# A change to a kernel

A Trainium2 kernel in Tile. Each change is traced through the code before it is run; then its result is given, and at the end why.

## The inputs

From the reference program:

~~~python
kernel_name = 'mk_adj_preln_d2_adj_512_c6f238'
~~~

The reference program's inputs, by name, type and shape:

~~~text
x: float32 [64, 256, 512]
adj: bool [64, 256, 256]
L0_gnn_map_w: float32 [512, 512]
L0_gnn_map_b: float32 [512]
L0_gnn_q_w: float32 [512, 512]
L0_gnn_q_b: float32 [512]
L0_gnn_k_w: float32 [512, 512]
L0_gnn_k_b: float32 [512]
L0_gnn_gcn_map_w: float32 [512, 512]
L0_gnn_gcn_map_b: float32 [512]
L0_gnn_gcn_W: float32 [64, 64]
L1_gnn_Wq: float32 [512, 256]
L1_gnn_Wk: float32 [512, 256]
L1_gnn_Wv: float32 [512, 256]
L1_gnn_Wo: float32 [256, 512]
L1_gnn_bo: float32 [512]
~~~

## The kernel

This version passes the check below. Parts that the changes do not touch are left out, as marked.

~~~python
from contextlib import ExitStack
import concourse.bass as bass
import concourse.tile as tile
from concourse import mybir
from concourse.masks import make_identity
from concourse._compat import with_exitstack
F32 = mybir.dt.float32
BF16 = mybir.dt.bfloat16
I32 = mybir.dt.int32
U8 = mybir.dt.uint8
U16 = mybir.dt.uint16
AF = mybir.ActivationFunctionType
ALU = mybir.AluOpType
AX = mybir.AxisListType
BIG = 2.0 ** 100
LN_EPS = 1e-5
COS_EPS = 1e-8
THRESHOLD = 0.1
SUM_MAX = 2.0 ** 60
class Weights:
    BLOCKS = ((0, 0), (1, 0), (1, 1), (0, 1))
    def __init__(self, nc, const, a):
        P, D, DH = 128, a["x"].shape[2], 64
        self.nc, self.const, self.a = nc, const, a
        self.ident = const.tile([P, P], F32, name="ident")
        make_identity(nc, self.ident)
        self.gt = const.tile([P, P], F32, name="gt")
# ... lines 28 to 30 left out
        self.gb = const.tile([P, D // P], F32, name="gb")
        nc.scalar.dma_start(out=self.gb, in_=a["gcn_map_b"].rearrange("(c p) -> p c", p=P))
        self.ident_b = const.tile([P, P], BF16, name="ident_b")
        nc.vector.tensor_copy(self.ident_b, self.ident)
        self.below = const.tile([P, 1], F32, name="below")
        nc.vector.memset(self.below, -THRESHOLD)
        self.ones = const.tile([P, DH], F32, name="ones")
        nc.vector.memset(self.ones, 1.0)
        self.blk32 = const.tile([P, 32], F32, name="blk32")
# ... lines 40 to 42 left out
        self.two = const.tile([P, 2, 32], F32, name="two")
# ... lines 44 to 46 left out
        self.wc = const.tile([P, 7, D // P // 2, D // 2], F32, name="wc")
        self.bc = const.tile([P, D], F32, name="bc")
    def load_w(self, key, name):
        ap = self.a[key]
        t = self.const.tile([128, ap.shape[0] // 128, ap.shape[1]], F32, name=name)
        self.nc.sync.dma_start(out=t, in_=ap.rearrange("(c p) f -> p c f", p=128))
        return t
    def load_seven(self, keys, name):
        aps = [self.a[k] for k in (keys if isinstance(keys, tuple) else (keys, keys))]
        half = aps[0].shape[0] // 2
        t = self.const.tile([128, 7, half // 128, half], F32, name=name)
        for n, (i, j) in enumerate(self.BLOCKS):
            f = 0 if isinstance(keys, tuple) else j * half
            block = aps[j][i * half:(i + 1) * half, f:f + half]
            self.nc.sync.dma_start(out=t[:, n], in_=block.rearrange("(c p) f -> p c f", p=128))
        return t
    def finish_seven(self, t):
        sub = self.nc.vector.tensor_sub
        sub(t[:, 5], t[:, 2], t[:, 3])
        sub(t[:, 3], t[:, 3], t[:, 0])
        sub(t[:, 4], t[:, 2], t[:, 3])
        sub(t[:, 6], t[:, 1], t[:, 4])
    def load_b(self, key, name):
        ap = self.a[key]
        t = self.const.tile([128, ap.shape[0] // 128], F32, name=name)
        self.nc.scalar.dma_start(out=t, in_=ap.rearrange("(c p) -> p c", p=128))
        return t
    def load_map(self):
        self.wm, self.bm = self.load_seven("map_wT", "wm"), self.load_b("map_b", "bm")
    def load_scores(self):
        self.wq, self.bq = self.load_seven("q_wT", "wq"), self.load_b("q_b", "bq")
        self.wk, self.bk = self.load_seven("k_wT", "wk"), self.load_b("k_b", "bk")
    def load_rest(self):
        self.wv1 = self.load_w("Wv", "wv1")
        self.wqk1 = self.load_seven(("Wq", "Wk"), "wqk1")
        self.wo1 = self.load_w("Wo", "wo1")
        bo = self.a["bo"]
        self.bo_b = self.const.tile([128, bo.shape[0]], F32, name="bo_b")
        self.nc.sync.dma_start(out=self.bo_b, in_=bass.AP(tensor=bo.tensor, offset=bo.offset,
                                                            ap=[[0, 128], [1, bo.shape[0]]]))
    def load_folded(self, gws):
        gw = self.a["gcn_map_w"].rearrange("(c p) f -> p c f", p=128)
        for k, t in enumerate(gws):
            self.nc.sync.dma_start(out=t, in_=gw[:, 2 * k:2 * k + 2, :])
    def fold(self, gws, bank, put):
        nc, P = self.nc, 128
        NKC = self.gb.shape[1]
        for c in range(NKC):
            p = bank(f"p_wc{c}", [P, NKC * P])
            for k in range(NKC):
                nc.tensor.matmul(p[:, k * P:(k + 1) * P], gws[k // 2][:, k % 2, c * P:(c + 1) * P], self.gt,
                                 start=True, stop=True)
            put(c, p)
    def fold_bias(self, gbb, bank):
        nc, P = self.nc, 128
        NKC = self.gb.shape[1]
        nc.vector.tensor_copy(gbb, self.gb[:, :, None].to_broadcast([P, NKC, P]))
        p = bank("p_bc", [P, NKC * P])
        for k in range(NKC):
            nc.tensor.matmul(p[:, k * P:(k + 1) * P], gbb[:, k, :], self.gt, start=True, stop=True)
        nc.vector.tensor_copy(self.bc, p)
    def put_seven(self, c, p):
        i, k = divmod(c, self.wc.shape[2])
        half = self.wc.shape[3]
        for j in range(2):
            self.nc.scalar.copy(self.wc[:, self.BLOCKS.index((i, j)), k, :], p[:, j * half:(j + 1) * half])
@with_exitstack
def fast_path(ctx, tc, a, w, chk, out):
    nc = tc.nc
    x, adj = a["x"], a["adj"]
    B, S, D = x.shape
    P, DH = 128, 64
    H0, NKC = D // DH, D // P
    INNER = a["Wq"].shape[1]
    H1, NIC = INNER // DH, INNER // P
    NT = S // P
    SCALE = DH ** -0.5
    io = ctx.enter_context(tc.tile_pool(name="io", bufs=4))
    sb2 = ctx.enter_context(tc.tile_pool(name="sb2", bufs=2))
    sb1 = ctx.enter_context(tc.tile_pool(name="sb1", bufs=1))
    small = ctx.enter_context(tc.tile_pool(name="small", bufs=4))
    dram = ctx.enter_context(tc.tile_pool(name="dram", bufs=2, space=bass.MemoryType.DRAM))
    ring = ctx.enter_context(tc.tile_pool(name="ring", bufs=8, space=bass.MemoryType.PSUM))
    x_t = x.rearrange("b (t p) d -> b p t d", p=P)
    adj_t = adj.rearrange("b (t p) c -> b p t c", p=P)
    out_t = out.rearrange("b (t p) d -> b p t d", p=P)
    def bank(name, shape=(P, 2, S), dtype=F32):
        return ring.tile(list(shape), dtype, tag="bank", name=name)
    class Graph:
        pass
    def load(i):
        g = Graph()
        g.i, g.last, g.e, g.d, g.far = i, i == B - 1, {}, {}, {}
        g.xs = io.tile([P, NT, D], F32, tag="xs", name=f"xs{i}")
        nc.sync.dma_start(out=g.xs, in_=x_t[i])
        g.ad = io.tile([P, NT, S], U8, tag="ad", name=f"ad{i}", bufs=3)
        nc.sync.dma_start(out=g.ad, in_=adj_t[i])
        return g
    def moments(g, tag):
        st = small.tile([P, NT, 6], F32, tag="st", name=f"st{tag}")
        g.mv = small.tile([P, NT, 2], F32, tag="mv", name=f"mv{tag}")
        for t in range(NT):
            nc.vector.bn_stats(st[:, t, :], g.xs[:, t, :])
            nc.vector.bn_aggr(g.mv[:, t, :], st[:, t, :])
        g.rs = small.tile([P, NT], F32, tag="rs", name=f"rs{tag}")
        nc.vector.tensor_scalar_add(g.rs, g.mv[:, :, 1], LN_EPS)
    def deviations(g):
        nc.scalar.activation(g.rs, g.rs, AF.Sqrt)
        nc.vector.reciprocal(g.rs, g.rs)
    def normalized(g, tag):
        g.xn = []
        for t in range(NT):
            xn = sb2.tile([P, D], F32, tag="xn", name=f"xn{tag}_{t}")
            nc.vector.tensor_scalar(xn, g.xs[:, t, :], g.mv[:, t, 0:1], g.rs[:, t:t + 1],
                                    op0=ALU.subtract, op1=ALU.mult)
            g.xn.append(xn)
    def turned(g, tag, home):
        hT = sb1.tile([P, NKC, S], F32, tag=home, name=f"hT{tag}")
        for t, xn in enumerate(g.xn):
            p = bank(f"p_t{tag}_{t}", [P, NKC, P])
            for c in range(NKC):
                nc.tensor.transpose(p[:, c, :], xn[:, c * P:(c + 1) * P], w.ident)
            nc.scalar.activation(hT[:, :, t * P:(t + 1) * P], p, AF.Relu)
        return hT
    def shifts(g, tag):
        deviations(g)
        g.shift = small.tile([P, NT], F32, tag="shift", name=f"shift{tag}")
        nc.vector.scalar_tensor_tensor(g.shift, g.mv[:, :, 0], -1.0, g.rs, op0=ALU.mult, op1=ALU.mult)
        g.flat = sb1.tile([P, NT, 2, D], U16, tag="kT", name=f"flat{tag}")
        g.turn = sb1.tile([P, 2, NKC, S], U16, tag="nT", name=f"turn{tag}")
    def sent(g, tag, t):
        xn = sb2.tile([P, D], F32, tag="xn", name=f"xn{tag}_{t}")
        nc.scalar.activation(xn, g.xs[:, t, :], AF.Relu, bias=g.shift[:, t:t + 1], scale=g.rs[:, t:t + 1])
        bits = xn.bitcast(U16).rearrange("p (d k) -> p k d", k=2)
        for k in range(2):
            nc.scalar.copy(g.flat[:, t, k, :], bits[:, k, :])
            nc.sync.dma_start_transpose(out=g.turn[:, k, :, t * P:(t + 1) * P], in_=g.flat[:, t, k, :])
    def joined(g, tag):
        g.hT = sb1.tile([P, NKC, S], F32, tag="hT", name=f"hT{tag}")
        g.bits = g.hT.bitcast(U16).rearrange("p c (q k) -> p k c q", k=2)
    def join(g, k):
        nc.scalar.copy(g.bits[:, k], g.turn[:, k])
    HC = NKC // 2
    def left_factors(src, tag, name):
        a = [src[:, HC * k:HC * (k + 1), t * P:(t + 1) * P] for t in range(2) for k in range(2)]
        ss = sb1.tile([P, 4, HC, P], F32, tag=tag, name=f"{tag}{name}")
        nc.gpsimd.tensor_add(ss[:, 0], a[2], a[3])
        nc.gpsimd.tensor_sub(ss[:, 1], ss[:, 0], a[0])
        nc.gpsimd.tensor_sub(ss[:, 2], a[0], a[2])
        nc.gpsimd.tensor_sub(ss[:, 3], a[1], ss[:, 1])
        return a + [ss[:, k] for k in range(4)]
    def seven_products(left, wt, bias, dst, name, tokens_first=False):
        a11, a12, a21, a22, s1, s2, s3, s4 = left
        opened = set()
        def product(p, region, block, src):
            for c in range(HC):
                if tokens_first:
                    nc.tensor.matmul(region, src[:, c, :], wt[:, block, c, :],
                                     start=p not in opened, stop=True, skip_group_check=True)
                    opened.add(p)
                    continue
                for f in range(HC):
                    nc.tensor.matmul(region[:, f, :], wt[:, block, c, f * P:(f + 1) * P], src[:, c, :],
                                     start=p not in opened, stop=True, skip_group_check=True)
                    opened.add(p)
        shape = [P, HC * P] if tokens_first else [P, HC, P]
        def biased(region, features, what):
            t = sb2.tile(shape, F32, tag=f"u{what}", name=f"u{what}{name}")
            if bias is None:
                nc.scalar.copy(t, region)
                return t
            if tokens_first:
                nc.vector.tensor_add(t, region, bias[:, features * HC * P:(features + 1) * HC * P])
                return t
            for f in range(HC):
                m = HC * features + f
                nc.scalar.activation(t[:, f, :], region[:, f, :], AF.Identity, bias=bias[:, m:m + 1])
            return t
        def out(tokens, features, x, y):
            if tokens_first:
                d = dst[:, tokens, HC * P * features:HC * P * (features + 1)]
            else:
                d = dst[:, HC * features:HC * (features + 1), tokens * P:(tokens + 1) * P]
            nc.vector.tensor_add(d, x, y)
        p24 = bank(f"{name}_24", [P, 2] + shape[1:])
        product("24", p24[:, 0], 1, a12)
        if tokens_first:
            yield
        product("24", p24[:, 1], 6, a22)
        p2 = biased(p24[:, 0], 0, 2)
        p4 = biased(p24[:, 1], 0, 4)
        yield
        pz = bank(f"{name}_z", shape)
        product("z", pz, 0, a11)
        out(0, 0, pz, p2)
        p53 = bank(f"{name}_53", [P, 2] + shape[1:])
        product("53", p53[:, 0], 3, s1)
        product("53", p53[:, 1], 2, s4)
        p5 = biased(p53[:, 0], 1, 5)
        yield
        product("z", pz, 4, s2)
        u4 = sb1.tile(shape, F32, tag="uu", name=f"uu{name}")
        nc.vector.tensor_add(u4, pz, p5)
        out(0, 1, p53[:, 1], u4)
        yield
        product("z", pz, 5, s3)
        out(1, 1, pz, p5)
        out(1, 0, pz, p4)
        yield
    def edges(g):
        adb = sb1.tile([P, NT, S], BF16, tag="adb", name=f"adb{g.i}")
        nc.gpsimd.tensor_scalar(adb, g.ad, -1.0, 1.0, op0=ALU.mult, op1=ALU.add)
        g.keep = small.tile([P, NT], F32, tag="keep", name=f"keep{g.i}")
        nc.gpsimd.tensor_copy(g.keep, adb[:, :, 0])
        g.mask = sb2.tile([P, NT, S], BF16, tag="mask", name=f"mask{g.i}", bufs=3)
        for t in range(NT):
            nc.sync.dma_start_transpose(out=g.mask[:, :, t * P:(t + 1) * P], in_=adb[:, t, :])
    def mapped(g):
        g.mT = sb1.tile([P, NKC, S], F32, tag="mT", name=f"mT{g.i}")
        return seven_products(g.left_h, w.wm, w.bm, g.mT, f"p_m{g.i}")
    def squares(g):
        g.sq = sb1.tile([P, NKC, S], F32, tag="wide", name=f"sq{g.i}")
        for n in range(2):
            c = slice(2 * n, 2 * n + 2)
            nc.scalar.activation(g.sq[:, c, :], g.mT[:, c, :], AF.Square)
    def halved(g):
        g.left_m = left_factors(g.mT, "sm", g.i)
    def messages(g):
        g.sem = sb2.tile([P, NT, D], F32, tag="sem", name=f"sem{g.i}")
        return seven_products(g.left_h, w.wc, w.bc, g.sem, f"p_s{g.i}", tokens_first=True)
    def norms(g):
        p = bank(f"p_n{g.i}", [P, S])
        for c in range(NKC):
            nc.tensor.matmul(p[32 * c:32 * (c + 1), :], w.blk32, g.sq[:, c, :], start=True, stop=True)
        return p
    def lengths(g, p):
        g.rn = sb1.tile([P, S], F32, tag="rn", name=f"rn{g.i}")
        nc.vector.tensor_scalar_max(g.rn, p, COS_EPS * COS_EPS)
    def by_head(rows, step, dst, name):
        n = P // step
        by = dram.tile([n // 2, 2, S], F32, tag=f"by{step}", name=f"by_{name}")
        nc.sync.dma_start(out=by.rearrange("c s q -> (c s) q"), in_=rows[::step, :])
        for s in range(2):
            nc.sync.dma_start(out=dst[s * DH:(s + 1) * DH], in_=by[None, :, s, :].to_broadcast([DH, n // 2, S]))
    def spread(g):
        g.nT = sb1.tile([P, NKC, S], F32, tag="nT", name=f"nT{g.i}")
        by_head(g.rn, 16, g.nT, f"rn{g.i}")
    def units(g):
        nc.vector.tensor_mul(g.nT, g.nT, g.mT)
    def queries(g):
        g.qT = sb1.tile([P, NKC, S], F32, tag="qT", name=f"qT{g.i}")
        return seven_products(g.left_m, w.wq, w.bq, g.qT, f"p_q{g.i}")
    def keys(g):
        g.kT = sb1.tile([P, NKC, S], F32, tag="kT", name=f"kT{g.i}")
        return seven_products(g.left_m, w.wk, w.bk, g.kT, f"p_k{g.i}")
    def products(rows, cols, c, name):
        ps = [bank(f"{name}_{s}", [P, NT, S]) for s in range(2)]
        for j in range(NT):
            for s in range(2):
                h = slice(s * DH, (s + 1) * DH)
                nc.tensor.matmul(ps[s][:, j, :], rows[h, c, j * P:(j + 1) * P], cols[h, c, :], start=True, stop=True)
        return ps
    def exps(ps, name):
        e = sb2.tile([P, 2, NT * S], F32, tag="e", name=f"e{name}", bufs=6)
        for s, p in enumerate(ps):
            nc.scalar.activation(e[:, s, :], p.rearrange("p j q -> p (j q)"), AF.Exp, scale=SCALE)
        return e
    def masked(e, mask, edges):
        m = mask.rearrange("p j q -> p (j q)")[:, None, :].to_broadcast([P, 2, NT * S])
        if edges:
            nc.vector.scalar_tensor_tensor(e, m, 0.5, e, op0=ALU.is_lt, op1=ALU.mult)
        else:
            nc.vector.tensor_mul(e, e, m)
    def halves(e, name):
        d = sb2.tile([P, 2, S], F32, tag="d", name=f"d{name}", bufs=6)
        nc.gpsimd.tensor_add(d, e[:, :, :S], e[:, :, S:])
        return d
    def weighed(av, n, vs, q, h0):
        for j in range(NT):
            for s in range(2):
                nc.tensor.matmul(av[s * DH:(s + 1) * DH, n, :], vs[:, j, (h0 + s) * DH:(h0 + s + 1) * DH],
                                 q[:, s, j * S:(j + 1) * S], start=(j == 0), stop=(j == NT - 1))
    def cosines(g, c):
        ps = [bank(f"co{g.i}_{c}_{s}", [P, NT, S]) for s in range(2)]
        for j in range(NT):
            for s in range(2):
                h = slice(s * DH, (s + 1) * DH)
                nc.tensor.matmul(ps[s][:, j, j * P:], g.nT[h, c, j * P:(j + 1) * P], g.nT[h, c, j * P:],
                                 start=(j == 0), stop=True, skip_group_check=True)
        return ps
    def far_off(g, c, co):
        up = sb2.tile([P, 2, P], BF16, tag="up", name=f"up{g.i}_{c}", bufs=4)
        for s, p in enumerate(co):
            nc.scalar.activation(up[:, s, :], p[:, 0, P:], AF.Relu, bias=w.below)
            for lo, hi in ((0, S), (S + P, 2 * S)):
                e = g.e[c][:, s, lo:hi]
                nc.vector.scalar_tensor_tensor(e, p.rearrange("p j q -> p (j q)")[:, lo:hi], THRESHOLD, e,
                                               op0=ALU.is_gt, op1=ALU.mult)
        g.far[c] = sb2.tile([P, 2, P], BF16, tag="far", name=f"far{g.i}_{c}", bufs=4)
        nc.sync.dma_start_transpose(out=g.far[c], in_=up.rearrange("p s q -> p (s q)"))
    def far_added(g, c):
        if not g.last:
            nc.gpsimd.tensor_add(g.d[c], g.d[c], g.e[c][:, :, :S])
    def far_back(g, c):
        e = g.e[c][:, :, S:S + P]
        nc.vector.scalar_tensor_tensor(e, g.far[c], 0.0, e, op0=ALU.is_gt, op1=ALU.mult)
        if not g.last:
            nc.gpsimd.tensor_add(g.d[c], g.d[c], g.e[c][:, :, S:])
    def values(g, n):
        av = bank(f"av{g.i}_{n}")
        for c in (2 * n, 2 * n + 1):
            weighed(av, c - 2 * n, g.sem, g.e[c], 2 * c)
        nc.scalar.activation(g.avs[:, 2 * n:2 * n + 2, :], av, AF.Relu)
    def sums(g):
        sm = bank(f"sm{g.i}", [P, S])
        for n in range(2):
            for m in range(1 + NT if g.last else 1):
                for k in range(4):
                    c, s = 2 * n + k // 2, k % 2
                    part = g.e[c][:, s, (m - 1) * S:m * S] if m else g.d[c][:, s, :]
                    nc.tensor.matmul(sm[32 * k:32 * (k + 1), :], w.two[:, n, :], part, start=(n == 0 and m == 0),
                                     stop=(n == 1 and m == (NT if g.last else 0)))
        nc.scalar.activation(g.sms, sm, AF.Copy, accum_out=chk[:, g.i, 0:1])
    def sums_back(g):
        rt = bank(f"rt{g.i}", [P, NT, P])
        for t in range(NT):
            nc.tensor.transpose(rt[:, t, :], g.sms[:, t * P:(t + 1) * P], w.ident)
        r = small.tile([P, NT, 2, 4], F32, tag="r", name=f"r{g.i}", bufs=2)
        nc.vector.reciprocal(r, rt.rearrange("p t (k n) -> p t n k", n=32)[:, :, :2, :])
        rc = small.tile([P, NT, 2, 4], F32, tag="rc", name=f"rc{g.i}", bufs=2)
        nc.scalar.activation(rc, r, AF.Copy, accum_out=chk[:, g.i, 1:2])
        g.rk = small.tile([P, NT, H0], F32, tag="rk", name=f"rk{g.i}", bufs=2)
        for t in range(NT):
            nc.vector.tensor_scalar_mul(g.rk[:, t, :], r[:, t].rearrange("p n k -> p (n k)"), g.keep[:, t:t + 1])
    def heads_back(g):
        for t in range(NT):
            p = bank(f"p_l{g.i}_{t}", [P, NKC, P])
            for c in range(NKC):
                nc.tensor.transpose(p[:, c, :], g.avs[:, c, t * P:(t + 1) * P], w.ident)
            o = sb2.tile([P, H0, DH], F32, tag="xn", name=f"o{g.i}_{t}")
            nc.vector.tensor_mul(o, p.rearrange("p c (h d) -> p (c h) d", d=DH),
                                 g.rk[:, t, :, None].to_broadcast([P, H0, DH]))
            nc.gpsimd.tensor_add(g.xs[:, t, :], g.xs[:, t, :], o.rearrange("p h d -> p (h d)"))
    def queries_keys1(g):
        left = left_factors(g.h1T, "sh", f"1_{g.i}")
        qk = sb1.tile([P, 2 * NIC, S], F32, tag="qk1", name=f"qk1_{g.i}")
        g.q1T, g.k1T = qk[:, :NIC, :], qk[:, NIC:, :]
        return seven_products(left, w.wqk1, None, qk, f"p_qk1{g.i}")
    def values_in(g, t):
        if t == 0:
            g.v = sb1.tile([P, NT, INNER], F32, tag="v", name=f"v{g.i}")
            g.p_v = bank(f"p_v{g.i}", [P, NT, INNER])
        for c in range(NKC):
            nc.tensor.matmul(g.p_v[:, t, :], g.h1T[:, c, t * P:(t + 1) * P], w.wv1[:, c, :],
                             start=(c == 0), stop=(c == NKC - 1))
        if t == NT - 1:
            nc.vector.tensor_copy(g.v, g.p_v)
    def values1(b):
        av = bank(f"av1_{b.i}")
        for c in range(NIC):
            weighed(av, c, b.v, b.e1[c], 2 * c)
        nc.scalar.copy(b.avs1, av)
    def sums1(b):
        zb = bank(f"zb{b.i}", [P, S])
        last = NT - 1 if b.last else 0
        for m in range(last + 1):
            for h in range(H1):
                c, s = divmod(h, 2)
                part = b.e1[c][:, s, m * S:(m + 1) * S] if b.last else b.d1[c][:, s, :]
                nc.tensor.matmul(zb[32 * h:32 * (h + 1), :], w.ones[:, :32], part, start=(m == 0), stop=(m == last))
        own = sb1.tile([P, 2, NIC, S], F32, tag="qk1", name=f"own{b.i}")
        b.avs1, b.z = own[:, 0], own[:, 1]
        b.rz = sb1.tile([P, S], F32, tag="rz", name=f"rz{b.i}")
        nc.scalar.activation(b.rz, zb, AF.Copy, accum_out=chk[:, b.i, 2:3])
        nc.vector.reciprocal(b.rz, b.rz)
        by_head(b.rz, 32, b.z, f"rz{b.i}")
    def divided(b):
        nc.vector.tensor_mul(b.avs1, b.avs1, b.z)
    def result(b, t):
        p = bank(f"p_o{b.i}_{t}", [P, D])
        for c in range(NIC):
            nc.tensor.matmul(p, b.avs1[:, c, t * P:(t + 1) * P], w.wo1[:, c, :], start=(c == 0), stop=(c == NIC - 1))
        nc.vector.tensor_add(b.xs[:, t, :], p, b.xs[:, t, :])
    def period(i):
        g = graphs.get(i) if i < B else None
        b, nx, n2 = graphs.get(i - 1), graphs.get(i + 1), graphs.get(i + 2)
        def off_edges(*cs):
            for c in cs if g else ():
                masked(g.e[c], g.mask, edges=False)
        def halved_sums(*cs):
            for c in cs if g else ():
                g.d[c] = halves(g.e[c], f"0_{i}_{c}")
        if b:
            b.e1 = [exps(products(b.k1T, b.q1T, c, f"sc1_{b.i}_{c}"), f"1_{b.i}_{c}") for c in range(NIC)]
        if g:
            for c in range(NKC):
                g.e[c] = exps(products(g.kT, g.qT, c, f"sc0_{i}_{c}"), f"0_{i}_{c}")
        if b:
            for c in range(NIC):
                masked(b.e1[c], b.mask, edges=True)
            if b.last:
                for t in range(NT):
                    values_in(b, t)
        if nx:
            m, s = mapped(nx), messages(nx)
            next(m)
            next(s)
        off_edges(0, 1)
        halved_sums(1, 0)
        if b and not b.last:
            b.d1 = [halves(b.e1[c], f"1_{b.i}_{c}") for c in range(NIC)]
        if g:
            units(g)
        if nx:
            next(m)
        off_edges(2)
        halved_sums(2)
        if nx:
            next(m)
            next(s)
            next(m)
            halved(nx)
        if g:
            for c in range(NKC):
                far_off(g, c, cosines(g, c))
                if c == 0:
                    off_edges(3)
                    halved_sums(3)
            for c in range(NKC):
                far_added(g, c)
        if n2:
            shifts(n2, f"0_{n2.i}")
        if nx:
            q = queries(nx)
            next(q)
            next(s)
        if n2:
            sent(n2, f"0_{n2.i}", 0)
        if nx:
            next(q)
            squares(nx)
            next(s)
        if n2:
            sent(n2, f"0_{n2.i}", 1)
        for c in range(NKC):
            if nx and c < 3:
                next((q, s, q)[c])
            if g:
                far_back(g, c)
        if nx:
            lengths(nx, norms(nx))
        if i == 0:
            w.finish_seven(w.wqk1)
        if b:
            sums1(b)
            values1(b)
        if g:
            g.avs = sb1.tile([P, NKC, S], F32, tag="wide", name=f"avs{i}")
            g.sms = sb1.tile([P, S], F32, tag="sms", name=f"sms{i}")
            values(g, 0)
            values(g, 1)
            sums(g)
        if n2:
            joined(n2, f"0_{n2.i}")
            join(n2, 0)
        if nx:
            k = keys(nx)
            next(k)
        if b:
            nc.scalar.activation(b.rz, b.rz, AF.Copy, accum_out=chk[:, b.i, 3:4])
        if g:
            sums_back(g)
            heads_back(g)
        if n2:
            join(n2, 1)
        if nx:
            next(k)
        if n2:
            edges(n2)
        if b:
            divided(b)
        if g:
            moments(g, f"1_{i}")
        if nx:
            next(k)
        if g:
            deviations(g)
        if g:
            normalized(g, f"1_{i}")
        if nx:
            nc.scalar.activation(nx.rn, nx.rn, AF.Sqrt)
        nc.scalar.activation(spare[:, 1:], spare[:, :1], AF.Exp)
        if b:
            for t in range(NT):
                result(b, t)
                if b.last:
                    nc.sync.dma_start(out=out_t[b.i][:, t], in_=b.xs[:, t])
            if not b.last:
                nc.sync.dma_start(out=out_t[b.i], in_=b.xs)
        if i + 3 < B:
            graphs[i + 3] = load(i + 3)
        if g:
            g.h1T = turned(g, f"1_{i}", "wide")
            j = queries_keys1(g)
            for t in range(NT):
                nc.gpsimd.tensor_add(g.xs[:, t, :], g.xs[:, t, :], w.bo_b)
        if nx:
            next(k)
        if g:
            next(j)
        if nx:
            nc.vector.reciprocal(nx.rn, nx.rn)
            spread(nx)
        if g:
            next(j)
        if g:
            next(j)
            if not g.last:
                values_in(g, 0)
            next(j)
        if n2:
            n2.left_h = left_factors(n2.hT, "sh", n2.i)
        if i + 3 < B:
            moments(graphs[i + 3], f"0_{i + 3}")
        if g and not g.last:
            values_in(g, 1)
    def normal_input(g):
        g.hT = turned(g, f"0_{g.i}", "hT")
        g.left_h = left_factors(g.hT, "sh", g.i)
    with tc.manual_schedule():
        spare = small.tile([P, 2], F32, tag="spare", name="spare", bufs=1)
        nc.vector.memset(spare, 0.0)
        graphs = {0: load(0)}
        w.load_map()
        gws = [sb2.tile([P, 2, D], F32, tag="e", name=f"gw{k}", bufs=6) for k in range(2)]
        w.load_folded(gws)
        w.load_scores()
        graphs.update({n: load(n) for n in range(1, min(3, B))})
        w.load_rest()
        def normal(n):
            moments(graphs[n], f"0_{n}")
            deviations(graphs[n])
            normalized(graphs[n], f"0_{n}")
        g = graphs[0]
        normal(0)
        normal_input(g)
        edges(g)
        w.finish_seven(w.wm)
        m = mapped(g)
        next(m)
        next(m)
        w.fold(gws, bank, w.put_seven)
        next(m)
        w.finish_seven(w.wq)
        next(m)
        halved(g)
        squares(g)
        w.finish_seven(w.wk)
        q, k, s = queries(g), keys(g), messages(g)
        next(q)
        lengths(g, norms(g))
        w.fold_bias(sb2.tile([P, NKC, P], F32, tag="xn", name="gbb"), bank)
        w.finish_seven(w.wc)
        for step in (k, q, k, q, k, q, k):
            next(step)
        nc.scalar.activation(g.rn, g.rn, AF.Sqrt)
        nc.vector.reciprocal(g.rn, g.rn)
        spread(g)
        if B > 1:
            edges(graphs[1])
            normal(1)
        nc.scalar.activation(spare[:, 1:], spare[:, :1], AF.Exp)
        for _ in range(5):
            next(s)
        if B > 1:
            normal_input(graphs[1])
        if B > 2:
            moments(graphs[2], "0_2")
        for i in range(B + 1):
            period(i)
@with_exitstack
def general_path(ctx, tc, a, w, out):
    nc = tc.nc
    x, adj = a["x"], a["adj"]
    B, S, D = x.shape
    P, DH = 128, 64
    H0, NKC = D // DH, D // P
    INNER = a["Wq"].shape[1]
    H1, NIC = INNER // DH, INNER // P
    NT = S // P
    SCALE = DH ** -0.5
    one = ctx.enter_context(tc.tile_pool(name="gone", bufs=1))
    wq = one.tile([P, NKC, D], F32, tag="gwq", name="gwq")
    nc.sync.dma_start(out=wq, in_=a["q_wT"].rearrange("(c p) f -> p c f", p=P))
    wm = one.tile([P, NKC, D], F32, tag="gwm", name="gwm")
    nc.sync.dma_start(out=wm, in_=a["map_wT"].rearrange("(c p) f -> p c f", p=P))
    wc = one.tile([P, NKC, D], F32, tag="gwc", name="gwc")
    gws = [one.tile([P, 2, D], F32, tag=f"ggw{k}", name=f"ggw{k}") for k in range(2)]
    w.load_folded(gws)
    wk = one.tile([P, NKC, D], F32, tag="gwk", name="gwk")
    nc.sync.dma_start(out=wk, in_=a["k_wT"].rearrange("(c p) f -> p c f", p=P))
    wq1, wk1 = (one.tile([P, NKC, INNER], F32, tag=f"g{k}", name=f"g{k}") for k in ("Wq", "Wk"))
    for t, k in ((wq1, "Wq"), (wk1, "Wk")):
        nc.sync.dma_start(out=t, in_=a[k].rearrange("(c p) f -> p c f", p=P))
    two = ctx.enter_context(tc.tile_pool(name="gtwo", bufs=2))
    small = ctx.enter_context(tc.tile_pool(name="gsmall", bufs=4))
    ps2 = ctx.enter_context(tc.tile_pool(name="gps2", bufs=2, space=bass.MemoryType.PSUM))
    ps1 = ctx.enter_context(tc.tile_pool(name="gps1", bufs=4, space=bass.MemoryType.PSUM))
    blk = one.tile([P, P], F32, tag="gblk", name="gblk")
# ... lines 656 to 659 left out
    adj_t = adj.rearrange("b (t p) c -> p (b t) c", p=P)
    out_t = out.rearrange("b (t p) d -> p (b t) d", p=P)
    def bank(name, shape):
        return ps1.tile(shape, F32, tag="gbank", name=name)
    def norm_relu_T(xs, tag):
        hT = one.tile([P, NKC, S], F32, tag="ghT", name=f"ghT{tag}")
        for t in range(NT):
            st = small.tile([P, 6], F32, tag="gst", name=f"gst{tag}_{t}")
            mv = small.tile([P, 2], F32, tag="gmv", name=f"gmv{tag}_{t}")
            rs = small.tile([P, 1], F32, tag="grs", name=f"grs{tag}_{t}")
            nc.vector.bn_stats(st, xs[:, t, :])
            nc.vector.bn_aggr(mv, st)
            nc.vector.tensor_scalar_add(rs, mv[:, 1:2], LN_EPS)
            nc.scalar.activation(rs, rs, AF.Sqrt)
            nc.vector.reciprocal(rs, rs)
            xn = two.tile([P, D], F32, tag="gxn", name=f"gxn{tag}_{t}")
            nc.vector.tensor_scalar(xn, xs[:, t, :], mv[:, 0:1], rs, op0=ALU.subtract, op1=ALU.mult)
            p = bank(f"gp_t{tag}_{t}", [P, NKC, P])
            for c in range(NKC):
                nc.tensor.transpose(p[:, c, :], xn[:, c * P:(c + 1) * P], w.ident)
            nc.scalar.activation(hT[:, :, t * P:(t + 1) * P], p, AF.Relu)
        return hT
    def features_first(wt, src, m, name):
        p = bank(name, [P, S])
        nk = wt.shape[1]
        for c in range(nk):
            nc.tensor.matmul(p, wt[:, c, m * P:(m + 1) * P], src[:, c, :], start=(c == 0), stop=(c == nk - 1))
        return p
    def tokens_first(wt, src, t, name):
        nk, width = wt.shape[1], wt.shape[2]
        p = bank(name, [P, width])
        for c in range(nk):
            nc.tensor.matmul(p, src[:, c, t * P:(t + 1) * P], wt[:, c, :], start=(c == 0), stop=(c == nk - 1))
        return p
    def exp_scores(neg, qT, kT, t, c0, name, sums=None):
        sc = ps2.tile([P, 2, 2, S], F32, tag="gsc", name=f"gsc{name}")
# ... lines 696 to 702 left out
        mx = small.tile([P, 2, 2], F32, tag="gmx", name=f"gmx{name}")
        nc.vector.tensor_reduce(mx, sc, AX.X, ALU.max)
        nc.vector.tensor_scalar_mul(mx, mx, -SCALE)
        e = two.tile([P, 2, 2, S], F32, tag="ge", name=f"ge{name}")
# ... lines 707 to 712 left out
    def mix(e, v, h0, name):
        eT = two.tile([P, 2, 2, NT, P], F32, tag="geT", name=f"geT{name}")
# ... lines 715 to 720 left out
        av = bank(f"gp_av{name}", [P, 4, DH + 1])
# ... lines 722 to 729 left out
    with tc.For_i(0, B) as b:
        xs = one.tile([P, NT, D], F32, tag="gxs", name="gxs")
        nc.sync.dma_start(out=xs, in_=x_t[:, bass.ds(b * NT, NT), :])
        ad = one.tile([P, NT, S], U8, tag="gad", name="gad")
        nc.sync.dma_start(out=ad, in_=adj_t[:, bass.ds(b * NT, NT), :])
        neg0 = one.tile([P, NT, S], BF16, tag="gneg0", name="gneg0")
        nc.gpsimd.tensor_scalar(neg0, ad, -BIG, 0.0, op0=ALU.mult, op1=ALU.add)
        neg1 = one.tile([P, NT, S], BF16, tag="gneg1", name="gneg1")
        nc.gpsimd.tensor_scalar(neg1, ad, -1.0, BIG, op0=ALU.add, op1=ALU.mult)
        keep = one.tile([P, NT], F32, tag="gkeep", name="gkeep")
        nc.gpsimd.tensor_scalar(keep, ad[:, :, 0], -1.0, 1.0, op0=ALU.mult, op1=ALU.add)
        hT = norm_relu_T(xs, "0")
        mT = one.tile([P, NKC, S], F32, tag="gmT", name="gmT")
        nT = one.tile([P, NKC, S], F32, tag="gnT", name="gnT")
# ... lines 744 to 746 left out
        sem = one.tile([P, NT, H0, DH + 1], F32, tag="gsem", name="gsem")
# ... lines 748 to 752 left out
        for m in range(NKC):
            sq = two.tile([P, S], F32, tag="gsq", name=f"gsq{m}")
# ... lines 755 to 757 left out
            rn = two.tile([P, S], F32, tag="grn", name=f"grn{m}")
# ... lines 759 to 762 left out
        qT = one.tile([P, NKC, S], F32, tag="gqT", name="gqT")
        kT = one.tile([P, NKC, S], F32, tag="gkT", name="gkT")
# ... lines 765 to 769 left out
        for t in range(NT):
            for g in range(H0 // 4):
                name = f"0_{t}_{g}"
                zs = small.tile([P, 4], F32, tag="gzs", name=f"gzs{name}")
                e = exp_scores(neg0, qT, kT, t, 2 * g, name, sums=zs)
                co = ps2.tile([P, 2, 2, S], F32, tag="gsc", name=f"gco{name}")
# ... lines 776 to 782 left out
                r = small.tile([P, 4], F32, tag="gr", name=f"gr{name}")
# ... lines 784 to 786 left out
                o = two.tile([P, 4, DH], F32, tag="go", name=f"go{name}")
# ... lines 788 to 794 left out
        q1T = one.tile([P, NIC, S], F32, tag="gq1T", name="gq1T")
        k1T = one.tile([P, NIC, S], F32, tag="gk1T", name="gk1T")
# ... lines 797 to 799 left out
        v = one.tile([P, NT, H1, DH + 1], F32, tag="gv", name="gv")
# ... lines 801 to 804 left out
        for t in range(NT):
# ... lines 806 to 808 left out
            r = small.tile([P, 4], F32, tag="gr", name=f"gr{name}")
            nc.vector.reciprocal(r, av[:, :, DH])
            o = two.tile([P, 4, DH], F32, tag="go", name=f"go{name}")
# ... lines 812 to 816 left out
            oT = two.tile([P, NIC, P], F32, tag="goT", name=f"goT{name}")
# ... lines 818 to 821 left out
            y = two.tile([P, D], F32, tag="gy", name=f"gy{name}")
# ... lines 823 to 845 left out
):
# ... lines 847 to 849 left out
    P = 128
    const = ctx.enter_context(tc.tile_pool(name="const", bufs=1))
    w = Weights(nc, const, a)
    B = x.shape[0]
    chk = const.tile([P, B, 4], F32, name="chk")
    nc.vector.memset(chk, 0.0)
    fast_path(tc, a, w, chk, out)
    bad = const.tile([1, 1], I32, name="bad")
    with tc.tile_pool(name="fps", bufs=1, space=bass.MemoryType.PSUM) as psum:
        nc.vector.tensor_single_scalar(chk, chk, SUM_MAX, op=ALU.is_le)
        ok = const.tile([P, 1], F32, name="ok")
        nc.vector.tensor_reduce(ok, chk, AX.XY, ALU.min)
        p = psum.tile([1, P], F32, name="p_ok")
        nc.tensor.transpose(p, ok, w.ident)
        low = const.tile([1, 1], F32, name="low")
# ... lines 865 to 868 left out
_INS = ["x", "adj", "L0_gnn_map_w", "L0_gnn_map_b", "L0_gnn_q_w", "L0_gnn_q_b", "L0_gnn_k_w", "L0_gnn_k_b",
        "L0_gnn_gcn_map_w", "L0_gnn_gcn_map_b", "L0_gnn_gcn_W", "L1_gnn_Wq", "L1_gnn_Wk", "L1_gnn_Wv",
        "L1_gnn_Wo", "L1_gnn_bo"]
_TRANSPOSED = {"L0_gnn_map_w", "L0_gnn_q_w", "L0_gnn_k_w", "L0_gnn_gcn_W"}
def kernel(**inputs):
# ... lines 874 to 880 left out
    for name in _INS:
# ... lines 882 to 884 left out
        args.append(nc.dram_tensor(f"in_{name}_dram", a.shape, _mybir.dt.from_np(a.dtype), kind="ExternalInput").ap())
    o = nc.dram_tensor("out_0_dram", inputs["x"].shape, _mybir.dt.float32, kind="ExternalOutput").ap()
# ... lines 887 to 891 left out
~~~

## The check

Each version is built for the chip and then run in the instruction-level simulator with its race detector on. The run must end, and the outputs must be finite and agree with the reference within bounds. A version can fail by a data race, a semaphore race, a deadlock, NaN or inf, wrong values, a read of memory that it has not written, or a refusal by the build. The simulator fills memory that was never written with NaN and refuses most reads of bytes that still belong to an earlier tile. Tile gives a tile its slot at its first write; tiles of one tag take their slots in the order in which the code first writes them, while other ready work may be reordered; a deadlock over slots is found when the kernel is built.

## Change 1, to the kernel above

~~~diff
--- before.py
+++ after.py
@@ -136,7 +136,7 @@
         pass
     def load(i):
         g = Graph()
-        g.i, g.last, g.e, g.d, g.far = i, i == B - 1, {}, {}, {}
+        g.i, g.e, g.d, g.far = i, {}, {}, {}
         g.xs = io.tile([P, NT, D], F32, tag="xs", name=f"xs{i}")
         nc.sync.dma_start(out=g.xs, in_=x_t[i])
         g.ad = io.tile([P, NT, S], U8, tag="ad", name=f"ad{i}", bufs=3)
@@ -344,29 +344,31 @@
                                                op0=ALU.is_gt, op1=ALU.mult)
         g.far[c] = sb2.tile([P, 2, P], BF16, tag="far", name=f"far{g.i}_{c}", bufs=4)
         nc.sync.dma_start_transpose(out=g.far[c], in_=up.rearrange("p s q -> p (s q)"))
-    def far_added(g, c):
-        if not g.last:
-            nc.gpsimd.tensor_add(g.d[c], g.d[c], g.e[c][:, :, :S])
+    def far_added(g, c, half):
+        nc.gpsimd.tensor_add(g.d[c], g.d[c], g.e[c][:, :, half * S:(half + 1) * S])
     def far_back(g, c):
         e = g.e[c][:, :, S:S + P]
         nc.vector.scalar_tensor_tensor(e, g.far[c], 0.0, e, op0=ALU.is_gt, op1=ALU.mult)
-        if not g.last:
-            nc.gpsimd.tensor_add(g.d[c], g.d[c], g.e[c][:, :, S:])
     def values(g, n):
         av = bank(f"av{g.i}_{n}")
         for c in (2 * n, 2 * n + 1):
             weighed(av, c - 2 * n, g.sem, g.e[c], 2 * c)
         nc.scalar.activation(g.avs[:, 2 * n:2 * n + 2, :], av, AF.Relu)
-    def sums(g):
-        sm = bank(f"sm{g.i}", [P, S])
-        for n in range(2):
-            for m in range(1 + NT if g.last else 1):
-                for k in range(4):
-                    c, s = 2 * n + k // 2, k % 2
-                    part = g.e[c][:, s, (m - 1) * S:m * S] if m else g.d[c][:, s, :]
-                    nc.tensor.matmul(sm[32 * k:32 * (k + 1), :], w.two[:, n, :], part, start=(n == 0 and m == 0),
-                                     stop=(n == 1 and m == (NT if g.last else 0)))
+    def sums(g, parts, name):
+        sm = bank(f"{name}{g.i}", [P, S])
+        for c in range(NKC):
+            ps = parts(c)
+            for j, part in enumerate(ps):
+                for s in range(2):
+                    n, k = divmod(2 * c + s, 4)
+                    nc.tensor.matmul(sm[32 * k:32 * (k + 1), :], w.two[:, n, :], part[:, s, :],
+                                     start=(n == 0 and j == 0), stop=(n == 1 and j == len(ps) - 1))
+        return sm
+    def total(g, sm):
+        g.sms = sb1.tile([P, S], F32, tag="sms", name=f"sms{g.i}")
         nc.scalar.activation(g.sms, sm, AF.Copy, accum_out=chk[:, g.i, 0:1])
+    def both(e):
+        return [e[:, :, m * S:(m + 1) * S] for m in range(NT)]
     def sums_back(g):
         rt = bank(f"rt{g.i}", [P, NT, P])
         for t in range(NT):
@@ -392,32 +394,33 @@
         qk = sb1.tile([P, 2 * NIC, S], F32, tag="qk1", name=f"qk1_{g.i}")
         g.q1T, g.k1T = qk[:, :NIC, :], qk[:, NIC:, :]
         return seven_products(left, w.wqk1, None, qk, f"p_qk1{g.i}")
-    def values_in(g, t):
-        if t == 0:
+    def values_in(g, t, cs=range(NKC)):
+        if t == 0 and cs[0] == 0:
             g.v = sb1.tile([P, NT, INNER], F32, tag="v", name=f"v{g.i}")
             g.p_v = bank(f"p_v{g.i}", [P, NT, INNER])
-        for c in range(NKC):
+        for c in cs:
             nc.tensor.matmul(g.p_v[:, t, :], g.h1T[:, c, t * P:(t + 1) * P], w.wv1[:, c, :],
                              start=(c == 0), stop=(c == NKC - 1))
-        if t == NT - 1:
-            nc.vector.tensor_copy(g.v, g.p_v)
     def values1(b):
         av = bank(f"av1_{b.i}")
         for c in range(NIC):
             weighed(av, c, b.v, b.e1[c], 2 * c)
-        nc.scalar.copy(b.avs1, av)
-    def sums1(b):
+        return av
+    def own(b, home):
+        own = sb1.tile([P, 2, NIC, S], F32, tag=home, name=f"own{b.i}")
+        b.avs1, b.z = own[:, 0], own[:, 1]
+    def sums1(b, parts):
         zb = bank(f"zb{b.i}", [P, S])
-        last = NT - 1 if b.last else 0
-        for m in range(last + 1):
-            for h in range(H1):
-                c, s = divmod(h, 2)
-                part = b.e1[c][:, s, m * S:(m + 1) * S] if b.last else b.d1[c][:, s, :]
-                nc.tensor.matmul(zb[32 * h:32 * (h + 1), :], w.ones[:, :32], part, start=(m == 0), stop=(m == last))
-        own = sb1.tile([P, 2, NIC, S], F32, tag="qk1", name=f"own{b.i}")
-        b.avs1, b.z = own[:, 0], own[:, 1]
+        for c in range(NIC):
+            ps = parts(c)
+            for j, part in enumerate(ps):
+                for s in range(2):
+                    h = 2 * c + s
+                    nc.tensor.matmul(zb[32 * h:32 * (h + 1), :], w.ones[:, :32], part[:, s, :],
+                                     start=(j == 0), stop=(j == len(ps) - 1))
         b.rz = sb1.tile([P, S], F32, tag="rz", name=f"rz{b.i}")
         nc.scalar.activation(b.rz, zb, AF.Copy, accum_out=chk[:, b.i, 2:3])
+    def inverted(b):
         nc.vector.reciprocal(b.rz, b.rz)
         by_head(b.rz, 32, b.z, f"rz{b.i}")
     def divided(b):
@@ -428,148 +431,195 @@
             nc.tensor.matmul(p, b.avs1[:, c, t * P:(t + 1) * P], w.wo1[:, c, :], start=(c == 0), stop=(c == NIC - 1))
         nc.vector.tensor_add(b.xs[:, t, :], p, b.xs[:, t, :])
     def period(i):
-        g = graphs.get(i) if i < B else None
-        b, nx, n2 = graphs.get(i - 1), graphs.get(i + 1), graphs.get(i + 2)
+        g, nx = graphs[i], graphs[i + 1]
+        b, n2 = graphs.get(i - 1), graphs.get(i + 2)
         def off_edges(*cs):
-            for c in cs if g else ():
+            for c in cs:
                 masked(g.e[c], g.mask, edges=False)
         def halved_sums(*cs):
-            for c in cs if g else ():
+            for c in cs:
                 g.d[c] = halves(g.e[c], f"0_{i}_{c}")
         if b:
             b.e1 = [exps(products(b.k1T, b.q1T, c, f"sc1_{b.i}_{c}"), f"1_{b.i}_{c}") for c in range(NIC)]
-        if g:
-            for c in range(NKC):
-                g.e[c] = exps(products(g.kT, g.qT, c, f"sc0_{i}_{c}"), f"0_{i}_{c}")
+        for c in range(NKC):
+            g.e[c] = exps(products(g.kT, g.qT, c, f"sc0_{i}_{c}"), f"0_{i}_{c}")
         if b:
             for c in range(NIC):
                 masked(b.e1[c], b.mask, edges=True)
-            if b.last:
-                for t in range(NT):
-                    values_in(b, t)
-        if nx:
-            m, s = mapped(nx), messages(nx)
-            next(m)
-            next(s)
+        m, s = mapped(nx), messages(nx)
+        next(m)
+        next(s)
         off_edges(0, 1)
         halved_sums(1, 0)
-        if b and not b.last:
+        if b:
             b.d1 = [halves(b.e1[c], f"1_{b.i}_{c}") for c in range(NIC)]
-        if g:
-            units(g)
-        if nx:
-            next(m)
+        units(g)
+        next(m)
         off_edges(2)
         halved_sums(2)
-        if nx:
-            next(m)
-            next(s)
-            next(m)
-            halved(nx)
-        if g:
-            for c in range(NKC):
-                far_off(g, c, cosines(g, c))
-                if c == 0:
-                    off_edges(3)
-                    halved_sums(3)
-            for c in range(NKC):
-                far_added(g, c)
+        next(m)
+        next(s)
+        next(m)
+        halved(nx)
+        for c in range(NKC):
+            far_off(g, c, cosines(g, c))
+            if c == 0:
+                off_edges(3)
+                halved_sums(3)
+        for c in range(NKC):
+            far_added(g, c, 0)
         if n2:
             shifts(n2, f"0_{n2.i}")
-        if nx:
-            q = queries(nx)
-            next(q)
-            next(s)
+        q = queries(nx)
+        next(q)
+        next(s)
         if n2:
             sent(n2, f"0_{n2.i}", 0)
-        if nx:
-            next(q)
-            squares(nx)
-            next(s)
+        next(q)
+        squares(nx)
+        next(s)
         if n2:
             sent(n2, f"0_{n2.i}", 1)
         for c in range(NKC):
-            if nx and c < 3:
+            if c < 3:
                 next((q, s, q)[c])
-            if g:
-                far_back(g, c)
-        if nx:
-            lengths(nx, norms(nx))
+            far_back(g, c)
+            far_added(g, c, 1)
+        lengths(nx, norms(nx))
         if i == 0:
             w.finish_seven(w.wqk1)
         if b:
-            sums1(b)
-            values1(b)
-        if g:
-            g.avs = sb1.tile([P, NKC, S], F32, tag="wide", name=f"avs{i}")
-            g.sms = sb1.tile([P, S], F32, tag="sms", name=f"sms{i}")
-            values(g, 0)
-            values(g, 1)
-            sums(g)
+            sums1(b, lambda c: [b.d1[c]])
+            own(b, "qk1")
+            inverted(b)
+            nc.scalar.copy(b.avs1, values1(b))
+        g.avs = sb1.tile([P, NKC, S], F32, tag="wide", name=f"avs{i}")
+        values(g, 0)
+        values(g, 1)
+        total(g, sums(g, lambda c: [g.d[c]], "sm"))
         if n2:
             joined(n2, f"0_{n2.i}")
             join(n2, 0)
-        if nx:
-            k = keys(nx)
-            next(k)
+        k = keys(nx)
+        next(k)
         if b:
             nc.scalar.activation(b.rz, b.rz, AF.Copy, accum_out=chk[:, b.i, 3:4])
-        if g:
-            sums_back(g)
-            heads_back(g)
+        sums_back(g)
+        heads_back(g)
         if n2:
             join(n2, 1)
-        if nx:
-            next(k)
+        next(k)
         if n2:
             edges(n2)
         if b:
             divided(b)
-        if g:
-            moments(g, f"1_{i}")
-        if nx:
-            next(k)
-        if g:
-            deviations(g)
-        if g:
-            normalized(g, f"1_{i}")
-        if nx:
-            nc.scalar.activation(nx.rn, nx.rn, AF.Sqrt)
+        moments(g, f"1_{i}")
+        next(k)
+        deviations(g)
+        normalized(g, f"1_{i}")
+        nc.scalar.activation(nx.rn, nx.rn, AF.Sqrt)
         nc.scalar.activation(spare[:, 1:], spare[:, :1], AF.Exp)
         if b:
             for t in range(NT):
                 result(b, t)
-                if b.last:
-                    nc.sync.dma_start(out=out_t[b.i][:, t], in_=b.xs[:, t])
-            if not b.last:
-                nc.sync.dma_start(out=out_t[b.i], in_=b.xs)
+            nc.sync.dma_start(out=out_t[b.i], in_=b.xs)
         if i + 3 < B:
             graphs[i + 3] = load(i + 3)
-        if g:
-            g.h1T = turned(g, f"1_{i}", "wide")
-            j = queries_keys1(g)
-            for t in range(NT):
-                nc.gpsimd.tensor_add(g.xs[:, t, :], g.xs[:, t, :], w.bo_b)
-        if nx:
-            next(k)
-        if g:
-            next(j)
-        if nx:
-            nc.vector.reciprocal(nx.rn, nx.rn)
-            spread(nx)
-        if g:
-            next(j)
-        if g:
-            next(j)
-            if not g.last:
-                values_in(g, 0)
-            next(j)
+        g.h1T = turned(g, f"1_{i}", "wide")
+        j = queries_keys1(g)
+        for t in range(NT):
+            nc.gpsimd.tensor_add(g.xs[:, t, :], g.xs[:, t, :], w.bo_b)
+        next(k)
+        next(j)
+        nc.vector.reciprocal(nx.rn, nx.rn)
+        spread(nx)
+        next(j)
+        next(j)
+        values_in(g, 0)
+        next(j)
         if n2:
             n2.left_h = left_factors(n2.hT, "sh", n2.i)
         if i + 3 < B:
             moments(graphs[i + 3], f"0_{i + 3}")
-        if g and not g.last:
-            values_in(g, 1)
+        values_in(g, 1)
+        nc.vector.tensor_copy(g.v, g.p_v)
+    def closing():
+        g, b = graphs[B - 1], graphs.get(B - 2)
+        for c in range(NKC):
+            g.e[c] = exps(products(g.kT, g.qT, c, f"sc0_{g.i}_{c}"), f"0_{g.i}_{c}")
+        units(g)
+        co = [cosines(g, c) for c in range(2)]
+        for c in range(NKC):
+            masked(g.e[c], g.mask, edges=False)
+        first = sb1.tile([P, S], F32, tag="rn", name="first")
+        nc.scalar.activation(first, sums(g, lambda c: both(g.e[c]), "se"), AF.Copy, accum_out=chk[:, g.i, 0:1])
+        for c in range(NKC):
+            far_off(g, c, co[c] if c < 2 else cosines(g, c))
+        if b:
+            b.e1 = [exps(products(b.k1T, b.q1T, c, f"sc1_{b.i}_{c}"), f"1_{b.i}_{c}") for c in range(NIC)]
+        for c in range(NKC):
+            far_back(g, c)
+        if b:
+            for c in range(NIC):
+                masked(b.e1[c], b.mask, edges=True)
+        g.avs = sb1.tile([P, NKC, S], F32, tag="wide", name=f"avs{g.i}")
+        values(g, 0)
+        values(g, 1)
+        if not b:
+            w.finish_seven(w.wqk1)
+        g.sms = sb1.tile([P, S], F32, tag="sms", name=f"sms{g.i}")
+        nc.vector.tensor_add(g.sms, sums(g, lambda c: both(g.e[c]), "sm"), first)
+        sums_back(g)
+        heads_back(g)
+        if b:
+            sums1(b, lambda c: both(b.e1[c]))
+            own(b, "kT")
+            nc.scalar.copy(b.avs1, values1(b))
+        moments(g, f"1_{g.i}")
+        deviations(g)
+        normalized(g, f"1_{g.i}")
+        nc.scalar.activation(spare[:, 1:], spare[:, :1], AF.Exp)
+        if b:
+            inverted(b)
+            nc.scalar.activation(b.rz, b.rz, AF.Copy, accum_out=chk[:, b.i, 3:4])
+        g.h1T = turned(g, f"1_{g.i}", "wide")
+        j = queries_keys1(g)
+        for t in range(NT):
+            nc.gpsimd.tensor_add(g.xs[:, t, :], g.xs[:, t, :], w.bo_b)
+        next(j)
+        next(j)
+        next(j)
+        values_in(g, 0, (0, 1))
+        next(j)
+        values_in(g, 0, (2, 3))
+        g.e1 = [exps(products(g.k1T, g.q1T, c, f"sc1_{g.i}_{c}"), f"1_{g.i}_{c}") for c in range(NIC)]
+        values_in(g, 1)
+        nc.scalar.copy(g.v, g.p_v)
+        if b:
+            divided(b)
+            result(b, 0)
+        for c in range(NIC):
+            masked(g.e1[c], g.mask, edges=True)
+        z = bank("z")
+        for c in range(NIC):
+            for j, part in enumerate(both(g.e1[c])):
+                for s in range(2):
+                    nc.tensor.matmul(z[s * DH:(s + 1) * DH, c, :], w.ones, part[:, s, :], start=(j == 0),
+                                     stop=(j == NT - 1))
+        spent = sb2.tile([P, NIC, S], F32, tag="xn", name="spent")
+        nc.scalar.activation(spent, z, AF.Copy, accum_out=chk[:, g.i, 2:3])
+        av = values1(g)
+        own(g, "qT")
+        if b:
+            result(b, 1)
+            nc.sync.dma_start(out=out_t[b.i], in_=b.xs)
+        for t in range(NT):
+            q = slice(t * P, (t + 1) * P)
+            nc.vector.reciprocal(g.z[:, :, q], z[:, :, q])
+            nc.vector.tensor_mul(g.avs1[:, :, q], av[:, :, q], g.z[:, :, q])
+            result(g, t)
+            nc.sync.dma_start(out=out_t[g.i][:, t], in_=g.xs[:, t])
+        nc.scalar.activation(spent, g.z, AF.Copy, accum_out=chk[:, g.i, 3:4])
     def normal_input(g):
         g.hT = turned(g, f"0_{g.i}", "hT")
         g.left_h = left_factors(g.hT, "sh", g.i)
@@ -622,8 +672,9 @@
             normal_input(graphs[1])
         if B > 2:
             moments(graphs[2], "0_2")
-        for i in range(B + 1):
+        for i in range(B - 1):
             period(i)
+        closing()
 @with_exitstack
 def general_path(ctx, tc, a, w, out):
     nc = tc.nc
~~~

### Trace

1. Hunks in order.
 - `load`: drops `g.last`.
 - `far_added(g, c, half)`: takes a half index; `far_back` loses its add.
 - `sums`, `total`, `both`: touch one bank, `sms`, chk column 0.
 - `values_in`: gains `cs` and loses the copy to `g.v`. `values1` returns its bank.
 - `own(b, home)`: tag becomes a parameter. `sums1` takes `parts`. `inverted` holds the reciprocal and `by_head`.
 - `period`: loses its guards and always has `g` and `nx`.
 - `closing`: new tail using tags `rn`, `e`, `wide`, `sms`, `kT`, `qT`, `qk1`, `v`, `xn`, the bank ring, chk columns 0 to 3.
 - Driver: `range(B - 1)`, then `closing()`.

2. Sizes. The code addresses two token tiles and four head quadrants: S=256, NT=2, D=512, NKC=4, INNER=256, NIC=2. `bank` is [128,2,256] F32, 2048 bytes, one PSUM bank; the ring holds all 8.

3. Does anything still read `g.last`? Its users were `far_added`, `far_back`, `sums`, `sums1` and `period`; all are rewritten. `graphs[i + 1]` for i = 0..B-2 reaches at most B-1, already loaded at the start or by `i + 3 < B`. At i=B-2, `graphs.get(B)` is None, so the `n2` branches are skipped.

4. Period sums. Formerly d = both masked halves, plus `e[:, :, :S]` and, after `far_back`, `e[:, :, S:]`. Now `far_added(g, c, 0)` follows every `far_off`, and `far_added(g, c, 1)` follows `far_back(g, c)`. The value is identical. Live `d` tiles are 4+2=6 against bufs=6.

5. `sums` indices: c=0 gives 2c+s=0,1, so n=0, k=0,1; c=1 gives n=0, k=2,3; c=2 gives n=1, k=0,1; c=3 gives n=1, k=2,3. Each quadrant gets start once (n=0, j=0) and stop at n=1, last j. Could one start erase another group? Each output is exactly 32 partitions at 32k, and the Trainium skill's PSUM page makes the clearing per bank and quadrant. Quadrants are independent.

6. `sums1` with two parts: h=2c+s writes quadrant h, start at j=0, stop at j=1. The same rule covers it. With `[b.d1[c]]` there is one matmul with both flags, as before.

7. Period's tail for `b`: `sums1`, `own(b, "qk1")`, `inverted`, then the copy into `avs1`, the former order. `values_in(g, 1)` is followed by `tensor_copy(g.v, g.p_v)`, now for graph B-2 too, which supplies `b.v` in `closing`. The messages generator has five yields and period calls it five times, so `sem` is complete.

8. `closing` denominator. `first` sums masked e. Then `far_off` scales columns 0:S and S+P:2S, `far_back` scales S:S+P, and the second `sums` adds cosine-filtered e. `g.sms` = second + `first`, which equals the old d sum plus both filtered halves. Could `far_off` overwrite e before the `se` matmuls read it? Tile tracks that write after read. The `tensor_add` takes one PSUM and one SBUF input, which is legal.

9. Does `first` in tag `rn` (bufs=1) displace live data? The previous tile is nx.rn of period B-2; its last reader is the DMA in `spread`, issued before `closing`. For B=1, `spread(g)` is likewise earlier. Both are [128,256] F32.

10. Tag `e`, bufs=6: `closing` writes g.e0..3, then b.e1 0,1, six in all. Next are g.e1[0] and g.e1[1], needing the slots of g.e[0] and g.e[1], whose last readers are `values` and the second `sums`. Those come earlier on TensorE and await nothing from g.e1. No cycle.

11. Bank ring by hand: sc0 uses 8 banks; co0, co1 use 4; `se` uses 1, held until `first`; co2 uses 2; co3 uses 2. Then sc1_b 4, av 2, sm, rt, p_l 2, zb, av1, transposes 2. For `j`: 24, z, 53. Then p_v, held through four sc1 banks until `scalar.copy`. Afterwards p_o, z, av, p_o, p_o, p_o: z and av are two held banks. Nowhere must the eighth successor of a held bank precede that bank's release.

12. `values_in(g, 0, (0, 1))` opens p_v; `next(j)` writes the product z bank, a different one; `(2, 3)` finishes with stop. `cs[0] == 0` is false there, so no second tile is made. `values_in(g, 1)` starts only after group 0 is complete; start clears bits, not data, so columns 0:256 stay.

13. `own(b, "kT")`: 2*2*256*4 = 4096 bytes, equal to kT. g.kT's last reads are the sc0 products. `own(g, "qT")` is likewise after the qT reads. b's qk1 tile is read by sc1_b before g's qk1 is first written. `avs1` of b is written by the copy and `b.z` by the DMAs in `inverted`, both before `divided`. The in-place Copy on `b.rz` after `by_head` needs a wait on the DMA reads, which Tile emits.

14. Tag `wide`: sq, avs, h1T of period B-2, then avs and h1T of g. Each former reader is earlier: `values_in(g, 1)` ends period's use, and the `heads_back` transposes precede `turned`. Tag `v`: `values1(b)` reads b.v before `scalar.copy(g.v, ...)`. Tag `xn`, bufs=2: `spent` is 2048 bytes and follows the transposes of both normalized tiles.

15. Last layer of g. `z[s * DH:(s + 1) * DH, c, :]` gets `w.ones` (128x64) times e1[c][:, s, half j], start j=0, stop j=1. The s=0 output covers quadrants 0,1 and s=1 covers 2,3. At c=1, start clears bits over finished c=0 data, which remains. The layout matches av: head 2c+s at partitions 64s, column block c. So replacing the DRAM spread gives the same divisor.

16. Two engines on bank z: ScalarE reads z into `spent` while VectorE takes `reciprocal(g.z[:, :, q], z[:, :, q])`. Is that a collision? The skill's PSUM page says two engines reading one bank and quadrant do collide. Both accesses are in one Tile tensor, where Tile's bank tracker serializes same-bank pairs of two engines. Only VectorE reads av. `tensor_mul` has one PSUM input.

17. Each `q` slice of g.z and avs1 is written before `result(g, t)`, which reads only slice t. The final Copy of all of g.z follows both writes. Rebinding `j` in the z loop comes after the generator's fourth next. chk columns 0 to 3 are each written for g; those of b are complete. The final use of chk is partly left out, but the values remain finite sums.

18. B=1: `finish_seven(w.wqk1)` runs under `if not b`, before `queries_keys1`. For B≥2, period 0 does it.

19. Weighing: no fault was found. The riskiest new access is the shared read of bank z by ScalarE and VectorE, closed by `z = bank("z")` being one tracked tile. Second is `first` in `rn`, closed by the earlier `spread`. The forecast is that the version passes.

Verdict before the run: it passes the check (chance of passing: 88 in 100).

### Result

The version passed the check. It also gave the right result on a Trainium2 chip.

## Why change 1 passed

A near version deadlocked:

~~~text
DeadlockException: Deadlock detected!
Tile qk1_63_36243 (needed by I-36264, InstTensorTensor from kernel.py::230) is waiting for a slot of tag 'qk1' of pool 'sb1' (bufs=1); all of that tag's slots are held by own62_36193.
If the tiles on a line above must be live at the same time, raise bufs= for their tag or give some of them another tag.
  line 936, in kernel: with _tile.TileContext(nc) as tc:
~~~

From that version to this one:

~~~diff
--- before.py
+++ after.py
@@ -407,6 +407,6 @@
             weighed(av, c, b.v, b.e1[c], 2 * c)
         return av
-    def own(b):
-        own = sb1.tile([P, 2, NIC, S], F32, tag="qk1", name=f"own{b.i}")
+    def own(b, home):
+        own = sb1.tile([P, 2, NIC, S], F32, tag=home, name=f"own{b.i}")
         b.avs1, b.z = own[:, 0], own[:, 1]
     def sums1(b, parts):
@@ -491,5 +491,5 @@
         if b:
             sums1(b, lambda c: [b.d1[c]])
-            own(b)
+            own(b, "qk1")
             inverted(b)
             nc.scalar.copy(b.avs1, values1(b))
@@ -566,4 +566,6 @@
         values(g, 0)
         values(g, 1)
+        if not b:
+            w.finish_seven(w.wqk1)
         g.sms = sb1.tile([P, S], F32, tag="sms", name=f"sms{g.i}")
         nc.vector.tensor_add(g.sms, sums(g, lambda c: both(g.e[c]), "sm"), first)
@@ -572,5 +574,5 @@
         if b:
             sums1(b, lambda c: both(b.e1[c]))
-            own(b)
+            own(b, "kT")
             nc.scalar.copy(b.avs1, values1(b))
         moments(g, f"1_{g.i}")
@@ -608,5 +610,5 @@
         nc.scalar.activation(spent, z, AF.Copy, accum_out=chk[:, g.i, 2:3])
         av = values1(g)
-        own(g)
+        own(g, "qT")
         if b:
             result(b, 1)
~~~

The weak place is the tail's life of `own` for graph `b`. `own(b, "kT")` makes the tile that holds `b.avs1` and `b.z`. It is written before `queries_keys1(g)` and still needed after it: `divided(b)`, `result(b, 0)` and `result(b, 1)` all follow the products of `g.k1T` and `g.q1T`. With tag `qk1`, one slot would have to hold `own` and the new `qk` together.

The near version's plain `own(b)` did that. Its message has `qk1_63` waiting at an InstTensorTensor, likely the `nc.vector.tensor_add(d, x, y)` of `seven_products`, while `own62` holds the only slot (bufs=1). `own62` is freed only by `result(b, 1)`, whose matmuls stand behind score matmuls that need `qk1_63`: a cycle.

The home `kT` has a dead occupant. `g.kT` is last read by the first score products of `closing`, and no later tile takes that tag. Both are 4096 bytes per partition. In `period`, `own(b, "qk1")` stays safe because `result(b, t)` precedes `queries_keys1(g)`, as in the passing kernel. The rule, one slot for a bufs=1 tag until its last reader, comes from the message and Tile's slot rule.

The trace in hindsight. Step 13 decided it: it shows the homes `kT` and `qT` are dead. It never says that `own` for `b` outlives the first write of g's `qk1`, so the reason for a new home is missing, and step 19 ranks bank z and `rn` as the main risks.

Step 7 is false in "now for graph B-2 too": formerly only graph B-1 was `last`, so B-2 already ran `values_in(g, 1)` with the copy to `g.v`.

The result settles the doubts on the ring of 8 banks, the six `e` slots, `first` in `rn`, and the ScalarE and VectorE accesses to bank z. The sizes in step 2 are inferred from indexing. The message's `own62` and `qk1_63` fit B=64, so the B=1 branches of steps 9 and 18 were likely not run.

To carry over. When a tail reorders work of two graphs under a bufs=1 tag, compare each tile's last reader with the first write of the tag's next tile, and check that this reader does not sit behind work that needs the next tile.
